# A change to a kernel

A Trainium2 kernel in Tile for eight cores. Each change is traced through the code before it is run; then its result is given, and at the end why.

## The inputs

From the reference program:

~~~python
kernel_name = 'mk_adaln_ffn_d1_seqx_r8_f84b39'
~~~

The reference program's inputs, by name, type and shape, before any split over the cores:

~~~text
x: bfloat16 [16, 128, 256]
cond_1024: bfloat16 [16, 128]
L0_cond_W3: bfloat16 [128, 256]
L0_cond_b3: bfloat16 [256]
L0_cond_W2: bfloat16 [256, 256]
L0_cond_b2: bfloat16 [256]
L0_ffn_w1: bfloat16 [1024, 256]
L0_ffn_w2: bfloat16 [256, 1024]
~~~

## The kernel

This version passes the check below.

~~~python
from concourse import bass, mybir
from concourse.libnrt import PhysicalAddress, logical_to_physical_core_id
from concourse.replica_groups import get_dma_mask_from_physical
F32 = mybir.dt.float32
BF = mybir.dt.bfloat16
FP16 = mybir.dt.float16
I16 = mybir.dt.int16
ALU = mybir.AluOpType
ACT = mybir.ActivationFunctionType
AX = mybir.AxisListType
ENG = mybir.EngineType
EPS = 1e-5
GROUPS = [list(range(8))]
SHARD = ("core_a", "core_b", "hbm")
def input_shard_spec():
    return {
        "x": (SHARD, None, None),
        "cond_1024": (SHARD, None),
        "L0_ffn_w1": (SHARD, None),
        "L0_ffn_w2": (None, SHARD),
    }
def kernel(tc, ins, outs):
    nc = tc.nc
    x, cond = ins["x"], ins["cond_1024"]
    W3, b3, W2, b2 = ins["L0_cond_W3"], ins["L0_cond_b3"], ins["L0_cond_W2"], ins["L0_cond_b2"]
    w1, w2 = ins["L0_ffn_w1"], ins["L0_ffn_w2"]
    out = outs[0]
    V, S, G, T, P = nc.vector, nc.scalar, nc.gpsimd, nc.tensor, nc.sync
    with (
        tc.tile_pool(name="sb", bufs=1) as sb,
        tc.tile_pool(name="ps", bufs=1, space=bass.MemoryType.PSUM) as ps,
    ):
        def sbt(shape, dt, name):
            return sb.tile(shape, dt, name=name)
        def bank(shape, dt, name, n):
            return ps.tile(shape, dt, name=name, tag=f"b{n}", bufs=1)
        recv1 = sbt([128, 8], F32, "recv1")
        recv2 = sbt([128, 8], F32, "recv2")
        w1r = [sbt([128, 8, 128], BF, f"w1r{n}") for n in range(2)]
        w1T = [sbt([128, 8, 128], BF, f"w1T{n}") for n in range(2)]
        w2T = sbt([128, 8, 256], BF, "w2T")
        every = [sbt([128, 8, 256], BF, f"every{t}") for t in range(2)]
        ov = out[:, :, :].rearrange("(r t) p d -> t p r d", t=2)
        with (
            tc.manual_schedule(engines={ENG.PE, ENG.Activation, ENG.DVE, ENG.Pool, ENG.SP}),
            tc.collective(
                replica_groups=GROUPS,
                shared_outs=[recv1[:], recv2[:], w1r[0][:], w1r[1][:], w2T[:], every[0][:], every[1][:]],
                sems=8,
            ) as cc,
        ):
            s_m1, s_m2, s_a, s_b, s_w2, *s_o = cc.sems
            w1s = sbt([128, 256], BF, "w1s")
            w2s = sbt([128, 2, 128], BF, "w2s")
            xs = sbt([128, 2, 256], BF, "xs")
            w2c = sbt([128, 2, 256], BF, "w2c")
            w3 = sbt([128, 256], BF, "w3")
            cT = sbt([128, 2], BF, "cT")
            b3T = sbt([128, 2], BF, "b3T")
            ones = sbt([128, 128], BF, "ones")
            V.memset(ones[:], 1.0)
            b2r = sbt([128, 256], BF, "b2r")
            V.memset(b2r[:], 0.0)
            P.dma_start(out=w1s[:], in_=w1[:, :])
            P.dma_start(out=xs[:], in_=x[:, :, :].rearrange("t p d -> p t d"))
            P.dma_start(out=w3[:], in_=W3[:, :])
            P.dma_start(out=cT[:], in_=cond[:, :].rearrange("t p -> p t"))
            P.dma_start(out=b3T[:], in_=b3[:].rearrange("(k p) -> p k", p=128))
            P.dma_start(out=b2r[0:1, :], in_=b2[:].rearrange("(a b) -> a b", a=1))
            P.dma_start(out=w2s[:], in_=w2[:, :].rearrange("(i p) h -> p i h", p=128))
            S.preload_act_table(ACT.Gelu_apprx_tanh)
            ident = sbt([128, 128], BF, "ident")
            G.affine_select(out=ident[:], in_=ones[:], compare_op=ALU.is_equal, fill=0.0,
                            base=0, pattern=[[-1, 128]], channel_multiplier=1)
            G.dma_start(out=w2c[:], in_=W2[:, :].rearrange("(k p) d -> p k d", p=128))
            onesN = sbt([128, 128], F32, "onesN")
            V.memset(onesN[:], 1.0 / 262144.0)
            floor = sbt([128, 8], F32, "floor")
            V.memset(floor[:, 0:7], -1.0)
            V.memset(floor[:, 7:8], EPS)
            frac = sbt([128, 5], F32, "frac")
            V.memset(frac[:, 0:4], 1.0)
            V.memset(frac[:, 4:5], 1.0 / 127.0)
            mm = sbt([128, 128], BF, "mm")
            V.tensor_scalar(mm[:], ident[:], 128.0, 1.0, ALU.mult, ALU.add)
            identh = sbt([128, 128], FP16, "identh")
            V.tensor_copy(identh[:], ident[:])
            dum = bank([128, 128], F32, "dum", 6)
            def bcast(dst, src, sem):
                cc.remote_dma_broadcast_einops(dst, src, remote_sem=sem, repeat="R p f -> S p R f")
            def warm(n):
                for _ in range(n):
                    T.matmul(dum[:, 0:128], lhsT=ones[:], rhs=ones[:], start=True, stop=True)
            acc1 = sbt([128, 1], F32, "acc1")
            acc2 = sbt([128, 1], F32, "acc2")
            V.tensor_reduce(acc1[:], w1s[:], AX.X, ALU.add, apply_absolute_value=True)
            cc.remote_dma_broadcast_einops(recv1[:].rearrange("p (r f) -> p r f", f=1), acc1[:], remote_sem=s_m1, repeat="R p f -> S p R f")
            cc.wait_inc(s_m1, 16, acquire=[recv1[:]])
            pw1 = [bank([128, 2, 64], BF, f"pw1{n}", 1 + n) for n in range(2)]
            px = [bank([128, 2, 128], F32, f"px{k}", 3 + k) for k in range(2)]
            pq = [bank([128, 2], F32, f"pq{k}", 5 + 2 * k) for k in range(2)]
            wo = [sbt([128, 2, 64], BF, f"wo{n}") for n in range(2)]
            warm(17)
            for n in range(2):
                for k in range(2):
                    T.transpose(pw1[n][:, k, :], w1s[n * 64:n * 64 + 64, k * 128:(k + 1) * 128],
                                ident[n * 64:n * 64 + 64, n * 64:n * 64 + 64])
            for n in (1, 0):
                S.activation(wo[n][:], pw1[n][:], ACT.Copy)
            bcast(w1r[0][:], wo[0][:].rearrange("p k h -> p (k h)"), s_a)
            cc.wait_inc(s_a, 16, acquire=[w1r[0][:]])
            bcast(w1r[1][:], wo[1][:].rearrange("p k h -> p (k h)"), s_b)
            cc.wait_inc(s_b, 16, acquire=[w1r[1][:]])
            warm(3)
            for t in range(2):
                for k in range(2):
                    T.matmul(px[k][:, t, :], lhsT=xs[:, t, k * 128:(k + 1) * 128], rhs=mm[:], start=True, stop=True)
            for k in range(2):
                T.matmul(pq[k][:], lhsT=w3[:, k * 128:(k + 1) * 128], rhs=cT[:], start=True, stop=True)
            warm(5)
            qe = [sbt([128, 2], F32, f"qe{k}") for k in range(2)]
            V.tensor_scalar(qe[0][:], pq[0][:], b3T[:, 0:1], 0.0, ALU.add, ALU.max)
            S.activation(qe[1][:], pq[1][:], ACT.Relu, bias=b3T[:, 1:2])
            xq = sbt([128, 2, 2, 128], BF, "xq")
            for t in range(2):
                V.tensor_scalar(xq[:, t, 0, :], px[0][:, t, :], qe[0][:, t:t + 1], None, ALU.mult)
                S.activation(xq[:, t, 1, :], px[1][:, t, :], ACT.Copy, scale=qe[1][:, t:t + 1])
            py = [bank([128, 256], F32, f"py{t}", 6 * t) for t in range(2)]
            pw2 = bank([128, 256], BF, "pw2", 2)
            p1 = bank([128, 2, 8], F32, "p1", 7)
            m1 = [sbt([128, 1], F32, f"m1{t}") for t in range(2)]
            r1 = [sbt([128, 1], F32, f"r1{t}") for t in range(2)]
            sc1 = [sbt([128, 1], F32, f"sc1{t}") for t in range(2)]
            yb = [sbt([128, 256], BF, f"yb{t}") for t in range(2)]
            yqT = sbt([128, 2, 2, 128], BF, "yqT")
            junk = [sbt([128, 256], BF, f"junk{t}") for t in range(2)]
            pyT = [bank([128, 2, 128], BF, f"pyT{t}", 3 + t) for t in range(2)]
            th = [sbt([128, 8], F32, f"th{i}") for i in range(2)]
            mean1, mean2 = th[0][:, 7:8], th[1][:, 7:8]
            rw = [sbt([128, 1], F32, f"rw{i}") for i in range(2)]
            wi = [sbt([128, 8, 128], I16, f"wi{n}") for n in range(2)]
            absw2 = sbt([128, 256], BF, "absw2")
            w2r = sbt([128, 256], BF, "w2r")
            w2i = sbt([128, 256], I16, "w2i")
            w2p = sbt([128, 256], BF, "w2p")
            def ymm(t):
                T.matmul(py[t][:], lhsT=ones[:], rhs=b2r[:], start=True, stop=False)
                for k in range(2):
                    T.matmul(py[t][:], lhsT=xq[:, t, k, :], rhs=w2c[:, k, :], start=False, stop=(k == 1))
            def wmean(i, recv):
                T.matmul(p1[:, i, :], lhsT=onesN[:], rhs=recv[:], start=True, stop=True)
            def wscan(i):
                V.tensor_tensor_scan(th[i][:], p1[:, i, :], floor[:], 0.0, ALU.add, ALU.max)
            def wrec(i):
                V.reciprocal(rw[i][:], th[i][:, 7:8])
            def kh(w, k):
                return w[:, :, k * 64:(k + 1) * 64]
            def yred(t):
                V.tensor_scalar(junk[t][:], py[t][:], 1.0 / 127.0, EPS / 127.0, ALU.mult, ALU.max, accum_out=m1[t][:])
            def ytr(t):
                for k in range(2):
                    T.transpose(pyT[t][:, k, :], yb[t][:, k * 128:(k + 1) * 128], ident[:])
            def yev(t):
                V.tensor_scalar(yqT[:, t, :, :], pyT[t][:], 128.0, 128.0, ALU.max, ALU.subtract)
            def yact(t):
                S.activation(yb[t][:], py[t][:], ACT.Copy, scale=r1[t][:], bias=128.0)
            T.matmul(py[0][:], lhsT=ones[:], rhs=b2r[:], start=True, stop=False)
            for k in range(2):
                T.matmul(py[0][:], lhsT=xq[:, 0, k, :], rhs=w2c[:, k, :], start=False, stop=(k == 1))
            wmean(0, recv1)
            ymm(1)
            S.activation(absw2[:], w2s[:].rearrange("p i h -> p (i h)"), ACT.Abs, accum_out=acc2[:])
            bcast(recv2[:].rearrange("p (r f) -> p r f", f=1), acc2[:], s_m2)
            cc.wait_inc(s_m2, 16, acquire=[recv2[:]])
            for i in range(2):
                T.transpose(pw2[:, i * 128:(i + 1) * 128], w2s[:, i, :], ident[:])
            dum = bank([128, 128], F32, "dum2", 5)
            warm(8)
            yred(0)
            wscan(0)
            V.reciprocal(r1[0][:], m1[0][:])
            wrec(0)
            yact(0)
            ytr(0)
            wmean(1, recv2)
            yred(1)
            V.tensor_scalar(kh(wi[0], 0), kh(w1r[0], 0), rw[0][:], 1.0, ALU.mult, ALU.min)
            V.tensor_tensor(sc1[0][:], m1[0][:], mean1, ALU.mult)
            V.reciprocal(r1[1][:], m1[1][:])
            V.tensor_scalar(kh(w1T[0], 0), kh(wi[0], 0), 1.0, -1.0, ALU.min, ALU.max)
            G.tensor_scalar(kh(wi[0], 1), kh(w1r[0], 1), rw[0][:], 0.0, ALU.mult, ALU.add)
            G.tensor_scalar(kh(wi[1], 0), kh(w1r[1], 0), rw[0][:], 0.0, ALU.mult, ALU.add)
            S.activation(kh(wi[1], 1), kh(w1r[1], 1), ACT.Copy, scale=rw[0][:])
            yact(1)
            S.activation(w2r[:], pw2[:], ACT.Copy)
            yev(0)
            V.tensor_scalar(kh(w1T[0], 1), kh(wi[0], 1), 1.0, -1.0, ALU.min, ALU.max)
            V.tensor_scalar(kh(w1T[1], 1), kh(wi[1], 1), 1.0, -1.0, ALU.min, ALU.max)
            wscan(1)
            V.tensor_scalar(kh(w1T[1], 0), kh(wi[1], 0), 1.0, -1.0, ALU.min, ALU.max)
            wrec(1)
            G.tensor_scalar(sc1[1][:], m1[1][:], mean1, 1.0, ALU.mult, ALU.mult)
            g = [sbt([128, 8, 128], F32, f"g{t}") for t in range(2)]
            nm = (2, 5)
            m2 = [sbt([128, nm[t]], F32, f"m2{t}") for t in range(2)]
            s2 = [sbt([128, nm[t]], F32, f"s2{t}") for t in range(2)]
            r2 = [sbt([128, 1], F32, f"r2{t}") for t in range(2)]
            sc2 = [sbt([128, 1], F32, f"sc2{t}") for t in range(2)]
            hq = [sbt([128, 8, 128], FP16, f"hq{t}") for t in range(2)]
            hqT = [sbt([128, 8, 128], BF, f"hqT{t}") for t in range(2)]
            phb = {(0, 0): 1, (0, 1): 5, (1, 0): 6, (1, 1): 7}
            pob = {(0, 0): 2, (0, 1): 0, (1, 0): 6, (1, 1): 7}
            pT, po = {}, {}
            def ffn1(t, n):
                ph = bank([128, 8, 64], F32, f"ph{t}{n}", phb[t, n])
                for i, k in enumerate((n, 1 - n)):
                    T.matmul(ph[:], lhsT=yqT[:, t, k, :], rhs=w1T[n][:, :, k * 64:(k + 1) * 64], start=(i == 0), stop=(i == 1))
                S.activation(g[t][:, :, n * 64:(n + 1) * 64], ph[:], ACT.Gelu_apprx_tanh, scale=sc1[t][:])
            def hmax(t, n, i, a=0, b=8):
                V.tensor_reduce(m2[t][:, i:i + 1], g[t][:, a:b, n * 64:(n + 1) * 64], AX.XY, ALU.max, apply_absolute_value=True)
            def last(t):
                return s2[t][:, nm[t] - 1:nm[t]]
            def hscan(t):
                V.tensor_tensor_scan(s2[t][:], m2[t][:], frac[:, 5 - nm[t]:], EPS, ALU.max, ALU.mult)
            def hrec(t):
                V.reciprocal(r2[t][:], last(t))
            def oscale(t):
                V.tensor_tensor(sc2[t][:], last(t), mean2, ALU.mult)
            def quant(e, t, a, b):
                e.tensor_scalar(hq[t][:, a:b, :], g[t][:, a:b, :], r2[t][:], 1536.0, ALU.mult, ALU.add)
            def quant_s(t, a, b):
                S.activation(hq[t][:, a:b, :], g[t][:, a:b, :], ACT.Copy, scale=r2[t][:], bias=1536.0)
            def tr(t, a, n, b):
                pT[t, a] = bank([128, n, 128], FP16, f"pT{t}{a}", b)
                for c in range(n):
                    T.transpose(pT[t, a][:, c, :], hq[t][:, a + c, :], identh[:])
            def ev(t, a, n=2, o=0):
                V.tensor_scalar(hqT[t][:, a + o:a + o + n, :], pT[t, a][:, o:o + n, :], 1536.0, None, ALU.subtract)
            def ev_s(t, a, n=2):
                S.activation(hqT[t][:, a:a + n, :], pT[t, a][:], ACT.Copy, bias=-1536.0)
            border = [[2, 3, 4, 5, 0, 1, 6, 7], [0, 1, 6, 7, 2, 3, 4, 5]]
            def mm2(t, a, b, h):
                if a == 0:
                    po[t, h] = bank([128, 128], F32, f"po{t}{h}", pob[t, h])
                for i in range(a, b):
                    c = border[t][i]
                    T.matmul(po[t, h][:], lhsT=hqT[t][:, c, :], rhs=w2T[:, c, h * 128:(h + 1) * 128], start=(i == 0), stop=(i == 7))
            def outp(t, h):
                n = slice(h * 128, h * 128 + 128)
                V.scalar_tensor_tensor(every[t][:, 0, n], po[t, h][:], sc2[t][:], xs[:, t, n], ALU.mult, ALU.add)
            ffn1(0, 0)
            ytr(1)
            ffn1(0, 1)
            yev(1)
            V.tensor_scalar(w2i[:], w2r[:], rw[1][:], 1.0, ALU.mult, ALU.min)
            V.tensor_scalar(w2p[:], w2i[:], -1.0, None, ALU.max)
            bcast(w2T[:], w2p[:], s_w2)
            cc.wait_inc(s_w2, 16, acquire=[w2T[:]])
            ffn1(1, 0)
            ffn1(1, 1)
            hmax(0, 0, 0)
            hmax(0, 1, 1)
            hmax(1, 0, 0, 0, 1)
            hscan(0)
            hmax(1, 0, 1, 1, 2)
            hrec(0)
            hmax(1, 0, 2, 2, 3)
            quant(V, 0, 2, 4)
            quant(G, 0, 0, 2)
            quant_s(0, 4, 6)
            quant(G, 0, 6, 8)
            dum = bank([128, 128], F32, "dum3", 0)
            warm(6)
            for a, b in ((2, 4), (4, 1), (0, 3), (6, 5)):
                tr(0, a, 2, b)
            hmax(1, 0, 3, 3, 8)
            hmax(1, 1, 4)
            ev_s(0, 2)
            ev_s(0, 4)
            ev(0, 0, 1, 0)
            ev_s(0, 6)
            hscan(1)
            ev(0, 0, 1, 1)
            hrec(1)
            oscale(0)
            quant(V, 1, 0, 1)
            quant(V, 1, 1, 2)
            quant_s(1, 2, 6)
            quant(G, 1, 6, 8)
            for a in (0, 2):
                mm2(0, a, a + 2, 0)
                mm2(0, a, a + 2, 1)
            mm2(0, 4, 8, 0)
            outp(0, 0)
            mm2(0, 4, 6, 1)
            tr(1, 0, 1, 4)
            mm2(0, 6, 8, 1)
            for a, n, b in ((1, 1, 1), (6, 2, 3), (2, 2, 5), (4, 2, 2)):
                tr(1, a, n, b)
            outp(0, 1)
            ev_s(1, 0, 1)
            ev_s(1, 1, 1)
            ev(1, 6)
            ev_s(1, 2)
            ev(1, 4)
            oscale(1)
            mm2(1, 0, 1, 0)
            mm2(1, 0, 1, 1)
            mm2(1, 1, 2, 0)
            mm2(1, 1, 2, 1)
            mm2(1, 2, 4, 0)
            mm2(1, 2, 3, 1)
            mm2(1, 4, 8, 0)
            outp(1, 0)
            mm2(1, 3, 8, 1)
            outp(1, 1)
            for arm in tc.SwitchCoreId([ENG.Pool, ENG.SP]):
                rank = arm.logical % 8
                base = arm.logical - rank
                root = logical_to_physical_core_id(base, arm.node_id_4)
                pa = PhysicalAddress.from_phys(root, node_id=arm.node_id_4)
                masks = [0] + [
                    get_dma_mask_from_physical(logical_to_physical_core_id(base + r, arm.node_id_4), root)
                    for r in range(1, 8)]
                incs = [bin(m).count("1") for m in masks]
                near = [r for r in range(1, 8) if incs[r] == 16]
                far = [r for r in range(1, 8) if incs[r] != 16]
                cuts = [near[:2], near[2:] + far[:2], far[2:]]
                sems = [s_m1, s_m2, s_a] + s_o
                parts = [(t, sems[3 * t + i], rs) for t in range(2) for i, rs in enumerate(cuts)]
                def store(t, rs, q=P):
                    while rs:
                        n = 1
                        while n < len(rs) and rs[n] - rs[n - 1] == rs[1] - rs[0]:
                            n += 1
                        sl = slice(rs[0], rs[n - 1] + 1, rs[1] - rs[0] if n > 1 else 1)
                        q.dma_start(out=ov[t][:, sl, :], in_=every[t][:, sl, :])
                        rs = rs[n:]
                if rank == 0:
                    for h in range(2):
                        n = slice(h * 128, h * 128 + 128)
                        P.dma_start(out=ov[0][:, 0:1, n], in_=every[0][:, 0:1, n])
                    store(1, [0], G)
                    for i, (t, sem, rs) in enumerate(parts):
                        cc.wait_inc(sem, (1 if rs == cuts[2] else 2) * sum(incs[r] for r in rs), acquire=[every[t][:, r, :] for r in rs])
                        store(t, sorted(rs))
                else:
                    for t in range(2):
                        sem = [p[1] for p in parts if p[0] == t and rank in p[2]][0]
                        for n in ([slice(0, 256)] if rank in cuts[2] else [slice(0, 128), slice(128, 256)]):
                            cc.remote_dma(every[t][:, rank, n], every[t][:, 0, n], remote_sem=sem,
                                          pid=pa.pnc, routing_id=pa.rid, dma_engine_mask=masks[rank])
~~~

## The check

Each version is built for the chip and then run in the instruction-level simulator with its race detector on. The run must end, and the outputs must be finite and agree with the reference within bounds. A version can fail by a data race, a semaphore race, a deadlock, NaN or inf, wrong values, a read of memory that it has not written, or a refusal by the build. The simulator fills memory that was never written with NaN and refuses most reads of bytes that still belong to an earlier tile. Tile gives a tile its slot at its first write; tiles of one tag take their slots in the order in which the code first writes them, while other ready work may be reordered; a deadlock over slots is found when the kernel is built.

## Change 1, to the kernel above

~~~diff
--- before.py
+++ after.py
@@ -227,7 +227,7 @@
             def oscale(t):
                 V.tensor_tensor(sc2[t][:], last(t), mean2, ALU.mult)
             def quant(e, t, a, b):
-                e.tensor_scalar(hq[t][:, a:b, :], g[t][:, a:b, :], r2[t][:], 1536.0, ALU.mult, ALU.add)
+                e.tensor_scalar(hq[t][:, a:b, :], g[t][:, a:b, :], last(t), 1536.0, ALU.divide, ALU.add)
             def quant_s(t, a, b):
                 S.activation(hq[t][:, a:b, :], g[t][:, a:b, :], ACT.Copy, scale=r2[t][:], bias=1536.0)
             def tr(t, a, n, b):
~~~

### Trace

1. One hunk, one line. In `quant(e, t, a, b)`, the pointer scalar `r2[t][:]` becomes `last(t)`, that is `s2[t][:, nm[t] - 1:nm[t]]`, and `ALU.mult` becomes `ALU.divide`. The 1536.0 add, the output `hq[t]` (FP16) and the input `g[t]` (F32, SBUF) stay. No PSUM bank, semaphore or tag changes. Callers are `quant(V, 0, 2, 4)`, `quant(G, 0, 0, 2)`, `quant(G, 0, 6, 8)`, `quant(V, 1, 0, 1)`, `quant(V, 1, 1, 2)` and `quant(G, 1, 6, 8)`.

2. Which bytes does `last(t)` name? `nm = (2, 5)`, so `s2[0]` is [128, 2] and the slice is column 1; `s2[1]` is [128, 5] and the slice is column 4. Both are [128, 1] F32 in SBUF at partition 0, at byte offsets 4 and 16, each a multiple of 4. `hrec` and `oscale` already read this very slice.

3. What value is there? `V.tensor_tensor_scan(s2[t][:], m2[t][:], frac[:, 5 - nm[t]:], EPS, ALU.max, ALU.mult)`. For t=0, `frac[:, 3:]` holds 1.0 and 1/127: column 0 is max(EPS, m2[0]), column 1 is max(that, m2[1])/127. For t=1, `frac[:, 0:]` is four 1.0 and then 1/127: columns 0 to 3 are running maxima, column 4 is the overall maximum/127. Thus last = amax/127, at least EPS/127, never zero.

4. Are the factors equivalent? `V.reciprocal(r2[t][:], last(t))` makes r2 = 127/amax. The old form is g*r2, the new form g/last, the same quantity. Is the operand order of the divide right? The tensor is the first operand and the scalar the second, as `ALU.subtract` with 1536.0 in `ev` shows: pT minus 1536. So the quotient is g/last, not last/g.

5. Range: at g = amax the quotient is 127; at -amax it is -127. After the add the values lie in 1409..1663, inside [1024, 2048), where fp16 steps by 1. The FP16 write therefore still rounds to an integer, and `ev` subtracts 1536. Quotient against product by a rounded reciprocal differs by an fp32 rounding or so, which can flip an occasional value at a half by one quantum of about amax/127. The columns quantised by `quant_s` keep r2, so chunks 4:6 of t=0 and 2:6 of t=1 use the product and the rest the quotient. Both use one scale, so `sc2` = last*mean2 fits both.

6. Is the written value there before each reader? t=0: DVE order is hscan(0), hmax(1,0,1), hrec(0), hmax(1,0,2), quant(V,0,2,4). The scan is traced before every quant, on Pool as well. Tile records the read of s2 by Pool and emits the wait on the DVE producer. For t=1: hscan(1), ev, hrec(1), oscale(0), then both V quants and the Pool one. The Pool read needs the scan only, an earlier point than r2. Could something overwrite s2 meanwhile? `s2[t]` is written once, by hscan(t), and each has its own name and slot, so no write-after-read appears.

7. Does r2 lose its last reader or its write? `quant_s` for both t still reads it, so hrec remains live and ordered.

8. Is the operator legal? On DVE the Trainium skill describes iterative-divide ALU operations `DIV_START`/`DIVIDE`, used by reciprocal; it gives no rule against divide in a tensor_scalar. On Pool the operands are SBUF only, with no PSUM, so the port rule holds. For the Pool's `ALU.divide` the Trainium skill does not say; the Q7 cores run a C++ loop, but no printed line shows a divide there. This remains a residual risk of a build refusal.

9. Neighbours: Pool quants for t=0 feed `tr(0, 0, ...)` and `tr(0, 6, ...)` through hq, whose written ranges are unchanged. Ranges 0:2, 2:4, 4:6, 6:8 cover t=0; 0:1, 1:2, 2:6, 6:8 cover t=1. All of hq is written. DVE input quadrants all start at partition 0.

10. Weighing: no race, slot or semaphore moves, and the arithmetic is the same within a rare half-way flip. The riskiest new access is Pool's read of `last(t)` as a divisor; its bytes come from `hscan(t)` and Tile's recorded dependency orders it. The forecast is a pass, with legality of the divide on Pool as the remaining doubt.

Verdict before the run: it passes the check (chance of passing: 73 in 100).

### Result

The version was refused by the build.

~~~text
AssertionError: tensor_scalar on nc.gpsimd: op0=divide and op1=add must each be one of bypass, add, subtract, mult, max, min, is_equal, is_gt, is_ge, is_le, is_lt, the Pool engine's TENSOR_SCALAR op set (neuron-cc: NCC_IXCG966 "Instruction engine check failed (Pool)"; a bit-vector op pair is a Vector-engine-only form there, NCC_IBIR766). not_equal and the bit-vector ops run on nc.vector.tensor_scalar; divide, pow, mod and abs_max on neither engine's tensor_scalar
~~~

## Why change 1 failed

Another version passed the same check. Against the failing version:

~~~diff
--- before.py
+++ after.py
@@ -46,7 +46,7 @@
             tc.collective(
                 replica_groups=GROUPS,
                 shared_outs=[recv1[:], recv2[:], w1r[0][:], w1r[1][:], w2T[:], every[0][:], every[1][:]],
-                sems=8,
+                sems=7,
             ) as cc,
         ):
             s_m1, s_m2, s_a, s_b, s_w2, *s_o = cc.sems
@@ -227,7 +227,7 @@
             def oscale(t):
                 V.tensor_tensor(sc2[t][:], last(t), mean2, ALU.mult)
             def quant(e, t, a, b):
-                e.tensor_scalar(hq[t][:, a:b, :], g[t][:, a:b, :], last(t), 1536.0, ALU.divide, ALU.add)
+                e.tensor_scalar(hq[t][:, a:b, :], g[t][:, a:b, :], r2[t][:], 1536.0, ALU.mult, ALU.add)
             def quant_s(t, a, b):
                 S.activation(hq[t][:, a:b, :], g[t][:, a:b, :], ACT.Copy, scale=r2[t][:], bias=1536.0)
             def tr(t, a, n, b):
@@ -326,7 +326,7 @@
                 near = [r for r in range(1, 8) if incs[r] == 16]
                 far = [r for r in range(1, 8) if incs[r] != 16]
                 cuts = [near[:2], near[2:] + far[:2], far[2:]]
-                sems = [s_m1, s_m2, s_a] + s_o
+                sems = [s_m1, s_m2, s_a, s_b] + s_o
                 parts = [(t, sems[3 * t + i], rs) for t in range(2) for i, rs in enumerate(cuts)]
                 def store(t, rs, q=P):
                     while rs:
~~~

The changed line in `quant` is `e.tensor_scalar(hq[t][:, a:b, :], g[t][:, a:b, :], last(t), 1536.0, ALU.divide, ALU.add)`. Its engine is the parameter `e`, and `quant(G, 0, 0, 2)`, `quant(G, 0, 6, 8)` and `quant(G, 1, 6, 8)` pass `nc.gpsimd`. The message names `op0=divide` and `op1=add` and lists the Pool engine's tensor_scalar set: bypass, add, subtract, mult, max, min and five compares. Divide is not in it, so the builder's assertion stops the build. The likely first refused call is `quant(G, 0, 0, 2)`, since it is the first Pool call of the helper; the message does not name the call.

The rule that decides the case comes from the message, not from a skill page. The same message says that divide is allowed on neither engine's tensor_scalar. By that text `quant(V, 0, 2, 4)`, which comes earlier in the code, also breaks the rule, although the reported assertion is the Pool one. Why the Vector call was not the one reported is not settled by the printed lines.

The repair returns to `r2[t][:]`, `1536.0, ALU.mult, ALU.add`. Both operators are in the list, so this cures the fault in the Pool and the Vector calls alike.

On a chip. The build refuses this version, so no program exists and nothing reaches a chip.

The trace in hindsight. Step 8 went wrong. It reached the deciding place, the Pool's `ALU.divide`, and left it as "a residual risk" while the forecast rested on a pass. For the Vector engine it took the `DIV_START`/`DIVIDE` ALU operations as support. The Trainium skill's page on VectorE's perf modes describes those as operations that `Reciprocal` uses, which does not show that tensor_scalar may take divide. The remark that the Q7 cores run a C++ loop says nothing of which operators the instruction accepts.

The printed code gave a hint: every Pool `tensor_scalar` in the passing kernel uses `ALU.mult` with `ALU.add` or `ALU.mult`, and quotients are made by `V.reciprocal` and then a multiply. That is a sign and not a proof; the rule itself is a fixed rule of the builder. Steps 2 to 7, on the bytes, the value, the range and the order of `last(t)`, hold against the code, but none of them decides the case. Step 10 named the read of `last(t)` as riskiest, where the operator was.

To carry over. When a change puts a new ALU operator into a helper whose engine is a parameter, check that operator against the allowed set of that instruction on each engine that the callers pass. Divide is refused in tensor_scalar on Pool and, by the message, on Vector too, even where multiplying by the reciprocal is accepted.
